# A change to a kernel

A Trainium2 kernel in raw Bass. Each change is traced through the code before it is run; then its result is given, and at the end why.

## The inputs

The reference program's inputs, by name, type and shape:

~~~text
L0_attn_h: float32 [2, 2048, 256]
L0_attn_gamma: float32 [256]
L0_attn_beta: float32 [256]
L0_attn_Wq: float32 [256, 1024]
L0_attn_bq: float32 [1024]
L0_attn_Wk: float32 [256, 1024]
L0_attn_bk: float32 [1024]
L0_attn_Wv: float32 [256, 1024]
L0_attn_bv: float32 [1024]
L0_attn_Wo: float32 [1024, 256]
L0_attn_bo: float32 [256]
L0_ffn_w_gate: int32 [768, 256]
L0_ffn_w_up: int32 [768, 256]
L0_ffn_w_down: int32 [256, 768]
~~~

## The kernel

This version passes the check below. Parts that the changes do not touch are left out, as marked.

~~~python
from contextlib import ExitStack
import concourse.bass as bass
from concourse import mybir
ALU = mybir.AluOpType
ACT = mybir.ActivationFunctionType
AX = mybir.AxisListType
F32 = mybir.dt.float32
F32R = mybir.dt.float32r
BF16 = mybir.dt.bfloat16
I32 = mybir.dt.int32
P = 128
BATCH, SEQ, DM = 2, 2048, 256
HEADS, DK = 16, 64
HALF = DK // 2
HID = 768
PAIRS = HEADS // 2
TT = SEQ // P
KC = DM // P
MC = HID // P
QKV = 3 * P
TG = 4
GROUPS = TT // TG
NB = 512
BLOCKS = SEQ // NB
OC = HEADS * DK // P
SCALE = DK ** -0.5
DEQ = 1.0 / 127.0
EPS = 1e-5
MASKED = -1e30
UNITS = [(b, j, max(0, j - 4 * b) * P) for b in range(BLOCKS) for j in range(4 * b + 4)]
NU = len(UNITS)
MUNITS = [(t, c, min(NB, (t + 1) * P - c * NB)) for t in range(TT) for c in range(t // 4 + 1)]
NM = len(MUNITS)
GU = 2
NG = NU // GU
AHEAD = 18
SLOTS = 5
CHUNKS = BATCH * GROUPS
TURNS = GROUPS * KC
STAT_TILES = [(TG * g, TG * (g + 1)) for g in range(GROUPS)] + [(TT, 2 * TT)]
def units_to(b):
    return sum(4 * a + 4 for a in range(b))
XUSE = {0: "R3", 1: "M1", 2: "R0", 3: "Q0", 4: "K0", 5: "M2", 6: "R1", 7: "Q1", 8: "K1", 9: "V0", 10: "Q2", 11: "M3",
        12: "R2", 13: "K2", 14: "V1", 15: "Q3", 16: "V2", 17: "K3", 18: "V3", 19: "M0"}
SUMMED = {g: int(x[1]) for g, x in XUSE.items() if x[0] == "R"}
TURN_M = {g: int(x[1]) for g, x in XUSE.items() if x[0] == "M"}
PIECE = {g: (int(x[1]), "QK".index(x[0])) for g, x in XUSE.items() if x[0] in "QK"}
VALUES = {g: int(x[1]) for g, x in XUSE.items() if x[0] == "V"}
EVICTED = {(g + 1) % NG: blk for g, blk in SUMMED.items()}
FIRST_MAXIMA = [range(4, 8), range(8, 12), range(12, 15), range(15, 18), range(18, 21), range(21, 24), range(24, 27),
                range(27, 31), range(31, 34), range(34, 37), range(37, 40)]
BLOCK_ENDS = [(units_to(b + 1) - 1) // GU for b in range(BLOCKS)]
HN_SPLIT = {1: 0, 4: 1, 8: 2, 12: 3}
FFN_SPLIT = {9: 0, 11: 1, 13: 2, 15: 3}
def postln_block_kernel(nc, h, gamma, beta, wqkv, bqk, bv, wo, bo, wgate_t, wup_t, wdown_t,
                        cos, sin, ident, masks, attn, hn_far, out):
    h, out = h.rearrange("b s d -> (b s) d"), out.rearrange("b s d -> (b s) d")
    with ExitStack() as ctx:
        def sb(name, shape, dt):
            return ctx.enter_context(nc.sbuf_tensor(name, shape, dt))
        def sem(name):
            return ctx.enter_context(nc.semaphore(name))
        cos_sb = sb("cos_sb", [P, SEQ], F32)
        sin_sb = sb("sin_sb", [P, SEQ], F32)
        id_f = sb("id_f", [P, P], F32)
        mask_b = sb("mask_b", [P, 4, P], BF16)
# ... lines 67 to 87 left out
        pause = sb("pause", [P, 1], F32)
        with ExitStack() as ctx_attn:
            def sba(name, shape, dt):
                return ctx_attn.enter_context(nc.sbuf_tensor(name, shape, dt))
            with nc.sbuf_tensor("hn_place", [P, 2, KC, SEQ], F32) as hn_place:
# ... lines 93 to 102 left out
            with nc.sbuf_tensor("qk1_place", [P, 2, KC, SEQ], F32) as qk1_place:
# ... lines 104 to 115 left out
        def split_sb(name, n):
            t = sb(name, [P, 2, n], F32R)
            return [t[:, 0, :], t[:, 1, :]]
        wo_raw = sb("wo_raw", [P, OC * DM], F32)
        silu_g = [wo_raw[:, 512 * i:512 * (i + 1)] for i in range(2)]
        hid_f = [wo_raw[:, 512 * i:512 * (i + 1)] for i in range(2, 4)]
        wo_raw = wo_raw[:, :]
        wo_hl = split_sb("wo_hl", OC * DM)
        wg_raw = sb("wg_raw", [P, KC * HID], I32)[:, :]
        wu_raw = sb("wu_raw", [P, KC * HID], I32)[:, :]
        wd_raw = sb("wd_raw", [P, MC * DM], I32)[:, :]
        wg_hl = split_sb("wg_hl", KC * HID)
        wu_hl = split_sb("wu_hl", KC * HID)
        wd_hl = split_sb("wd_hl", MC * DM)
        o_raw = sb("o_raw", [P, OC, 512], F32)
        o_t = split_sb("o_t", OC * 512)
        x1_t = split_sb("x1_t", KC * 512)
        hid_t = split_sb("hid_t", MC * 512)
        h_g = sb("h_g", [P, TG * DM], F32)[:, :]
        x1_keep = [sb(f"x1_keep{i}", [P, TG * DM], F32)[:, :] for i in range(2)]
        x1_g = sb("x1_g", [P, TG * DM], F32)[:, :]
        out_g = sb("out_g", [P, TG * DM], F32)[:, :]
        with ExitStack() as ctx_ps:
            s_ps = ctx_ps.enter_context(nc.psum_tensor("s_ps", [P, 4, NB], F32))
            m_ps = ctx_ps.enter_context(nc.psum_tensor("m_ps", [P, 2, NB], F32))
            o_ps = ctx_ps.enter_context(nc.psum_tensor("o_ps", [P, NB], F32))
            x_ps = ctx_ps.enter_context(nc.psum_tensor("x_ps", [P, NB], F32))
# ... lines 143 to 145 left out
        gu_ps = ctx.enter_context(nc.psum_tensor("gu_ps", [P, 4, 512], F32))
        y_ps = ctx.enter_context(nc.psum_tensor("y_ps", [P, TG * DM], F32))[:, :]
        z_ps = ctx.enter_context(nc.psum_tensor("z_ps", [P, TG * DM], F32))[:, :]
# ... lines 149 to 186 left out
        scored = sem("scored")
        exped = sem("exped")
        summed = sem("summed")
        pv_done = sem("pv_done")
        o_out = sem("o_out")
        r_done = sem("r_done")
        r_turned = sem("r_turned")
# ... lines 194 to 196 left out
        o_stored = sem("o_stored")
        wo_in = sem("wo_in")
        cw_in = sem("cw_in")
        hg_in = sem("hg_in")
        x_added = sem("x_added")
        x_kept = sem("x_kept")
        z_added = sem("z_added")
        cw_hi = sem("cw_hi")
        cw_lo = sem("cw_lo")
        o_in = sem("o_in")
        c_hi = sem("c_hi")
        c_lo = sem("c_lo")
# ... lines 209 to 212 left out
        out_rows = sem("out_rows")
        ln_stats = sem("ln_stats")
# ... lines 215 to 224 left out
        z_done = sem("z_done")
        tile_done = sem("tile_done")
        out_stored = sem("out_stored")
        FIRST, MIDDLE, SWITCH, LAST = "first", "middle", "switch", "last"
        def each_pair(engine, pair):
            pair(FIRST, 0, 0, 0, 0)
            with engine.Fori(0, PAIRS // 2 - 1) as two:
                pair(MIDDLE, two * 2 + 1, 1, two * 2 + 1, 0)
                pair(MIDDLE, two * 2 + 2, 0, two * 2 + 2, 0)
            pair(SWITCH, PAIRS - 1, 1, PAIRS - 1, 0)
            pair(MIDDLE, PAIRS, 0, 0, 1)
            with engine.Fori(0, PAIRS // 2 - 1) as two:
                pair(MIDDLE, two * 2 + (PAIRS + 1), 1, two * 2 + 1, 1)
                pair(MIDDLE, two * 2 + (PAIRS + 2), 0, two * 2 + 2, 1)
            pair(LAST, 2 * PAIRS - 1, 1, PAIRS - 1, 1)
        FINAL = 2 * PAIRS - 1
        def group_units(g):
            return range(GU * g, GU * g + GU)
# ... lines 243 to 249 left out
        def _(sp):
            def load_input(batch):
                for g in range(GROUPS):
                    r0 = batch * SEQ + g * TG * P
                    sp.dma_start(h_all[batch][:, TG * g:TG * (g + 1), :],
                                 h[r0:r0 + TG * P, :].rearrange("(t p) d -> p t d", p=P))\
                      .then_inc(h_in[batch * GROUPS + g], 16)
# ... lines 257 to 267 left out
            def load_o(rows):
                sp.dma_start(o_raw[:, :, :], attn[:, bass.ds(rows, NB)].rearrange("(k p) n -> p k n", p=P))\
                  .then_inc(o_in, 16)
            def load_h(rows):
                sp.dma_start(h_g.rearrange("p (t d) -> p t d", t=TG),
                             h[bass.ds(rows, TG * P), :].rearrange("(t p) d -> p t d", p=P)).then_inc(hg_in, 16)
            def store_out(rows):
                sp.dma_start(out[bass.ds(rows, TG * P), :].rearrange("(t p) d -> p t d", p=P),
                             out_g.rearrange("p (t d) -> p t d", t=TG)).then_inc(out_stored, 16)
# ... lines 277 to 282 left out
            def store_attn(it, head_rows, batch, blk):
                done = sp.snap(it * BLOCKS + (blk + 2))
                sp.wait_ge(normed, done)
                n0 = batch * SEQ + blk * NB
                sp.dma_start(attn[bass.ds(head_rows, P), n0:n0 + NB], o_n[:, :]).then_inc(o_stored, 16)
            def pair(kind, it, par, pr, batch):
                rows = sp.snap(pr * P)
                for g in range(NG):
# ... lines 291 to 307 left out
                    if g == 1 and kind is LAST:
# ... lines 309 to 314 left out
                        load_ffn(wd_raw, wdown_t, MC, cw_in)
                        sp.wait_ge(o_stored, 16 * BLOCKS * PAIRS + 16)
                        load_o(0)
                    if g in EVICTED and g != 1:
                        store_attn(it, rows, batch, EVICTED[g])
            load_input(0)
            for dst, src in ((id_f[:, :], ident), (gam[:, :], gamma), (bet[:, :], beta)):
                sp.dma_start(dst, src).then_inc(ln_in, 16)
            load_w(0)
            load_b(0, 0, 0)
# ... lines 325 to 338 left out
            for c in range(BLOCKS):
                here = slice(NB * c, NB * (c + 1))
                sp.wait_ge(a_affine, TURNS + KC * (c + 1))
                sp.dma_start(hn_far[:, :, here], hn_next[:, :, here]).then_inc(hn_stored, 16)
            each_pair(sp, pair)
            store_attn(FINAL, (PAIRS - 1) * P, 1, BLOCKS - 1)
            sp.wait_ge(o_stored, 16 * BLOCKS * 2 * PAIRS + 16)
            load_h(0)
            def load_chunk(c):
                sp.wait_ge(c_lo, c * OC)
                load_o(c * NB)
                sp.wait_ge(x_added, c)
                load_h(c * NB)
            load_chunk(1)
            load_chunk(2)
            for c in range(CHUNKS):
                if c + 3 < CHUNKS:
                    sp.wait_ge(c_lo, (c + 3) * OC)
                    load_o((c + 3) * NB)
                if c > 0:
                    sp.wait_ge(tile_done, c + 1)
                    store_out((c - 1) * NB)
                if c + 3 < CHUNKS:
                    sp.wait_ge(x_added, c + 3)
                    load_h((c + 3) * NB)
            sp.wait_ge(tile_done, CHUNKS + 1)
            store_out((CHUNKS - 1) * NB)
            sp.wait_ge(w_in, 48 * (BATCH * PAIRS + 1))
            sp.wait_ge(b_in, 32 * (BATCH * PAIRS + 1))
            sp.wait_ge(out_stored, 16 * BATCH * GROUPS + 16)
        @block.gpsimd
        def _(pool):
            pool.wait_ge(primed, 1)
            def next_rows(t):
                nc.gpsimd.tensor_scalar(h_all[1][:, t, :], h_all[1][:, t, :], mv[:, TT + t, 0:1],
                                        rstd[:, TT + t:TT + t + 1], ALU.subtract, ALU.mult).then_inc(next_norm, 1)
            def pair(kind, it, par, pr, batch):
                for u in range(NU):
                    blk, j, q0 = UNITS[u]
                    if j == 0 and blk > 0:
                        continue
                    pool.wait_ge(exped, it * NU + (u + 1))
                    if j <= 1 and (kind is not FIRST or blk >= 2):
                        pool.wait_ge(r_done, it * BLOCKS + (blk - 1))
                    for a in range(2):
                        sums = acc[:, blk % 2, a, q0:NB]
                        probs = pt[:, u % SLOTS, a, q0:NB]
                        if j == 0:
                            last = nc.gpsimd.tensor_tensor(acc[:, 0, a, 0:P], probs[:, 0:P],
                                                           ones_f[:, 0:1].broadcast_to([P, P]), ALU.mult)
                            if a == 1:
                                last.then_inc(summed, 1)
                        elif j == 1:
                            last = nc.gpsimd.tensor_tensor(sums, pt[:, (u - 1) % SLOTS, a, q0:NB], probs, ALU.add)
                            if a == 1:
                                last.then_inc(summed, 4 if blk > 0 else 3)
                        else:
                            pool.wait_ge(summed, it * (2 * NU) + (2 * u + a - 1))
                            nc.gpsimd.tensor_tensor(sums, sums, probs, ALU.add).then_inc(summed, 1)
            pool.wait_ge(a_rstd, len(STAT_TILES))
            for t in range(TT):
                next_rows(t)
            each_pair(pool, pair)
        @block.scalar
        def _(act):
# ... lines 404 to 441 left out
                two = 2 * (u % 2)
                nc.scalar.activation(pt[:, u % SLOTS, :, q0:NB], s_ps[:, two:two + 2, q0:NB], ACT.Exp, scale=SCALE)\
                  .then_inc(exped, 1)
            def attn_hi(c, k, first=False):
                act.wait_ge(o_in, c * 16 + 16)
                if not first:
                    act.wait_ge(y_done, c)
                nc.scalar.activation(o_t[0][:, 512 * k:512 * (k + 1)], o_raw[:, k, :], ACT.Copy).then_inc(c_hi, 1)
            def split_ffn(n):
                if n == 0:
                    act.wait_ge(wo_in, 16)
                else:
                    act.wait_ge(cw_in, 16 * n)
                dst, raw = ((wo_hl, wo_raw), (wg_hl, wg_raw), (wu_hl, wu_raw), (wd_hl, wd_raw))[n]
                nc.scalar.activation(dst[0], raw, ACT.Copy).then_inc(cw_hi, 1)
            def pair(kind, it, par, pr, batch):
                for g in range(NG):
# ... lines 459 to 474 left out
                            next_hi(HN_SPLIT[g], k)
                    if g in FFN_SPLIT and kind is LAST:
                        split_ffn(FFN_SPLIT[g])
            def affine(i):
                g, k = i // KC, i % KC
                act.wait_ge(a_turned, i + 1)
                if i >= 2:
                    act.wait_ge(a_lo, i - 1)
                nc.scalar.activation(hn_f[i % 2], a_bank[i % 2], ACT.Identity,
                                     bias=bet[:, k:k + 1], scale=gam[:, k:k + 1]).then_inc(a_affine, 1)
                act.wait_ge(a_affine, i + 1)
                nc.scalar.activation(hn[:, 0, k, NB * g:NB * (g + 1)], hn_f[i % 2], ACT.Copy).then_inc(a_hi, 1)
# ... lines 487 to 491 left out
            def next_hi(c, k):
                act.wait_ge(hn_in[c], 16)
                nc.scalar.activation(hn[:, 0, k, NB * c:NB * (c + 1)], hn_back[:, k, NB * c:NB * (c + 1)], ACT.Copy)\
                  .then_inc(a_hi, 1)
            def raw(c):
                for a in range(2):
                    piece_raw(0, c, a, 0, c % 2, first=(c == 0))
# ... lines 499 to 527 left out
            def root(n):
                act.wait_ge(ln_eps, n + 1)
                nc.scalar.activation(ln_dev[:, :], ln_mv[:, :, 1], ACT.Sqrt).then_inc(ln_std, 1)
            def x1_in(c, keep, kept_before=True):
                for k in range(KC):
                    act.wait_ge(x_turned, c * KC + (k + 1))
                    nc.scalar.activation(x1_t[0][:, 512 * k:512 * (k + 1)], gu_bank[2 + k], ACT.Copy).then_inc(x_hi, 1)
                if kept_before:
                    act.wait_ge(z_added, c)
                nc.scalar.activation(x1_keep[keep], x1_g, ACT.Copy).then_inc(x_kept, 1)
            def hidden(c, ahead):
                for m in range(MC + 1):
                    if m < MC:
                        act.wait_ge(gate_up, c * MC + (m + 1))
                        if m >= 2:
                            act.wait_ge(hid_done, c * MC + (m - 1))
                        nc.scalar.activation(silu_g[m % 2], gu_bank[2 - 2 * (m % 2)], ACT.Silu, scale=DEQ)\
                          .then_inc(silu_done, 1)
                    if m >= 1:
                        act.wait_ge(hid_done, c * MC + m)
                        nc.scalar.activation(hid_t[0][:, 512 * (m - 1):512 * m], hid_f[(m - 1) % 2], ACT.Copy)\
                          .then_inc(hid_hi, 1)
                    if ahead and m < MC:
                        attn_hi(c + 2, m)
                if ahead:
                    for k in range(MC, OC):
                        attn_hi(c + 2, k)
            def cycle(c, par, ahead, last=False):
                hidden(c, ahead)
                if not last:
                    x1_in(c + 1, 1 - par)
                    root(c * 2 + 1)
                if ahead:
                    root(c * 2 + 2)
            act.wait_ge(pv_done, 2 * PAIRS * NG)
            act.wait_ge(summed, 2 * PAIRS * 2 * NU)
            act.wait_ge(r_done, 2 * PAIRS * BLOCKS)
            for k in range(OC):
                attn_hi(0, k, True)
            for k in range(OC):
                attn_hi(1, k)
            root(0)
            x1_in(0, 0, False)
            hidden(0, True)
            root(1)
            x1_in(1, 1, False)
            root(2)
            with act.Fori(0, (CHUNKS - 4) // 2) as two:
                cycle(two * 2 + 1, 1, True)
                cycle(two * 2 + 2, 0, True)
            cycle(CHUNKS - 3, 1, True)
            cycle(CHUNKS - 2, 0, False)
            cycle(CHUNKS - 1, 1, False, True)
            root(2 * CHUNKS - 2)
            root(2 * CHUNKS - 1)
        @block.vector
        def _(dve):
            nc.vector.memset(mz[:, :, :], 0.0).then_inc(normed, 1)
# ... lines 586 to 664 left out
            def piece_lo(n, c, a, par):
                here = slice(NB * c, NB * (c + 1))
                dve.wait_ge(qk_hi, n * (2 * BLOCKS) + (2 * c + a + 1))
                nc.vector.tensor_tensor(qk[par][:, 2 + a, here], qc[:, c % 2, a, :], qk[par][:, a, here].bitcast(F32),
                                        ALU.subtract).then_inc(qk_lo, 1)
            def turn_sums(n, blk):
                dve.wait_ge(r_done, n * BLOCKS + (blk + 1))
                nc.vector.transpose(r_t[:, :], x_ps[:, :]).then_inc(r_turned, 1)
            def invert(n, blk):
                dve.wait_ge(r_turned, n * BLOCKS + (blk + 1))
                nc.vector.reciprocal(r_i[:, :], r_t[:, :].rearrange("p (c i) -> p c i", i=32)[:, :, 0])\
                  .then_inc(r_inv, 1)
                dve.wait_ge(r_inv, n * BLOCKS + (blk + 1))
                nc.vector.transpose(r_b[:, :], r_i[:, :].unsqueeze(2).broadcast_to([P, NB // 32, 32])).then_inc(r_back, 1)
            def divide(n, blk):
                dve.wait_ge(r_back, n * BLOCKS + (blk + 1))
                dve.wait_ge(o_out, n * BLOCKS + (blk + 1))
                dve.wait_ge(o_stored, (n * BLOCKS + blk) * 16 + 16)
                nc.vector.tensor_tensor(o_n[:, :], o_sum[:, :], r_b[:, :], ALU.mult).then_inc(normed, 1)
            def attn_lo(c, k):
                dve.wait_ge(c_hi, c * OC + (k + 1))
                nc.vector.tensor_tensor(o_t[1][:, 512 * k:512 * (k + 1)], o_raw[:, k, :],
                                        o_t[0][:, 512 * k:512 * (k + 1)].bitcast(F32), ALU.subtract).then_inc(c_lo, 1)
            def split_ffn(n):
                dst, raw = ((wo_hl, wo_raw), (wg_hl, wg_raw), (wu_hl, wu_raw), (wd_hl, wd_raw))[n]
                dve.wait_ge(cw_hi, n + 1)
                nc.vector.tensor_tensor(dst[1], raw, dst[0].bitcast(F32), ALU.subtract).then_inc(cw_lo, 1)
# ... lines 692 to 718 left out
                        piece_lo(it + 1, *PIECE[g - 2], 1 - par)
                    if g in FFN_SPLIT and kind is LAST:
                        split_ffn(FFN_SPLIT[g])
            def rest(i):
                g, k = i // KC, i % KC
                dve.wait_ge(a_hi, i + 1)
                nc.vector.tensor_tensor(hn[:, 1, k, 512 * g:512 * (g + 1)], hn_f[i % 2],
                                        hn[:, 0, k, 512 * g:512 * (g + 1)].bitcast(F32), ALU.subtract)\
                  .then_inc(a_lo, 1)
# ... lines 728 to 739 left out
            def remainders(c):
                for a in range(2):
                    piece_lo(0, c, a, 0)
# ... lines 743 to 779 left out
            remainders(2)
            remainders(3)
            each_pair(dve, pair)
            turn_sums(FINAL, BLOCKS - 1)
            invert(FINAL, BLOCKS - 1)
            divide(FINAL, BLOCKS - 1)
            def norm(x, n, rows_done):
                for t in range(TG):
                    nc.vector.bn_stats(ln_stat[:, t, :], x[:, t * DM:(t + 1) * DM]).then_inc(ln_stats, 1)
                dve.wait_ge(ln_stats, n * (2 * TG + 1) + TG)
                nc.vector.memset(pause[:, :], 0.0).then_inc(ln_stats, 1)
                for t in range(TG):
                    nc.vector.bn_aggr(ln_mv[:, t, :], ln_stat[:, t, :]).then_inc(ln_stats, 1)
                dve.wait_ge(ln_stats, n * (2 * TG + 1) + (2 * TG + 1))
                nc.vector.tensor_scalar(ln_mv[:, :, 1], ln_mv[:, :, 1], EPS, None, ALU.add).then_inc(ln_eps, 1)
                dve.wait_ge(ln_std, n + 1)
                nc.vector.reciprocal(ln_inv[:, :], ln_dev[:, :]).then_inc(ln_rstd, 1)
                dve.wait_ge(ln_rstd, n + 1)
                for t in range(TG):
                    nc.vector.tensor_scalar(x[:, t * DM:(t + 1) * DM], x[:, t * DM:(t + 1) * DM],
                                            ln_mv[:, t, 0:1], ln_inv[:, t:t + 1],
                                            ALU.subtract, ALU.mult).then_inc(rows_done, 1)
            def add_residual(c, first=False):
                dve.wait_ge(hg_in, c * 16 + 16)
                dve.wait_ge(y_done, c + 1)
                if not first:
                    dve.wait_ge(x_kept, c)
                    dve.wait_ge(x_turned, c * KC)
                nc.vector.scalar_tensor_tensor(x1_g, h_g, 2.0, y_ps, ALU.mult, ALU.add).then_inc(x_added, 1)
            def first_norm(c, n):
                dve.wait_ge(x_added, c + 1)
                x3 = x1_g.rearrange("p (t d) -> p t d", t=TG)
                nc.vector.tensor_tensor(x3, x3, bo_sb[:, :].unsqueeze(1).broadcast_to([P, TG, DM]),
                                        ALU.add).then_inc(x_biased, 1)
                dve.wait_ge(x_biased, c + 1)
                norm(x1_g, n, ln_rows)
            def x1_lo(c):
                for k in range(KC):
                    dve.wait_ge(x_hi, c * KC + (k + 1))
                    nc.vector.tensor_tensor(x1_t[1][:, 512 * k:512 * (k + 1)], gu_bank[2 + k],
                                            x1_t[0][:, 512 * k:512 * (k + 1)].bitcast(F32), ALU.subtract)\
                      .then_inc(x_lo, 1)
            def hidden(c, ahead):
                for m in range(MC + 1):
                    if m < MC:
                        dve.wait_ge(silu_done, c * MC + (m + 1))
                        if m >= 2:
                            dve.wait_ge(hid_hi, c * MC + (m - 1))
                            dve.wait_ge(hid_lo, c * MC + (m - 1))
                        nc.vector.scalar_tensor_tensor(hid_f[m % 2], gu_bank[3 - 2 * (m % 2)], DEQ,
                                                       silu_g[m % 2], ALU.mult, ALU.mult).then_inc(hid_done, 1)
                    if m >= 1:
                        dve.wait_ge(hid_hi, c * MC + m)
                        nc.vector.tensor_tensor(hid_t[1][:, 512 * (m - 1):512 * m], hid_f[(m - 1) % 2],
                                                hid_t[0][:, 512 * (m - 1):512 * m].bitcast(F32), ALU.subtract)\
                          .then_inc(hid_lo, 1)
                    if ahead and m < MC:
                        attn_lo(c + 2, m)
                if ahead:
                    for k in range(MC, OC):
                        attn_lo(c + 2, k)
            def second_norm(c, par, n):
                dve.wait_ge(z_done, c + 1)
                dve.wait_ge(x_kept, c + 1)
                dve.wait_ge(out_stored, c * 16 + 16)
                nc.vector.scalar_tensor_tensor(out_g, z_ps, DEQ, x1_keep[par], ALU.mult, ALU.add).then_inc(z_added, 1)
                dve.wait_ge(z_added, c + 2)
                norm(out_g, n, out_rows)
                dve.wait_ge(out_rows, c * TG + TG)
                nc.vector.memset(pause[:, :], 0.0).then_inc(tile_done, 1)
            def cycle(c, par, ahead):
                hidden(c, ahead)
                x1_lo(c + 1)
                second_norm(c - 1, 1 - par, c * 2 + 1)
                if ahead:
                    add_residual(c + 2)
                    first_norm(c + 2, c * 2 + 2)
            for k in range(OC):
                attn_lo(0, k)
            add_residual(0, True)
            for k in range(OC):
                attn_lo(1, k)
            first_norm(0, 0)
            x1_lo(0)
            add_residual(1)
            hidden(0, True)
            first_norm(1, 1)
            x1_lo(1)
            add_residual(2)
            first_norm(2, 2)
            with dve.Fori(0, (CHUNKS - 4) // 2) as two:
                cycle(two * 2 + 1, 1, True)
                cycle(two * 2 + 2, 0, True)
            cycle(CHUNKS - 3, 1, True)
            cycle(CHUNKS - 2, 0, False)
            hidden(CHUNKS - 1, False)
            second_norm(CHUNKS - 2, 0, 2 * CHUNKS - 2)
            second_norm(CHUNKS - 1, 1, 2 * CHUNKS - 1)
        @block.tensor
        def _(pe):
            def product(dst, lhs, rhs, first=True, last=True):
                nc.tensor.matmul(dst, lhs[0], rhs[0], start=first, stop=False)
                nc.tensor.matmul(dst, lhs[1], rhs[0], start=False, stop=False)
                return nc.tensor.matmul(dst, lhs[0], rhs[1], start=False, stop=last)
# ... lines 884 to 955 left out
            def weigh(kind, it, par, g):
                for u in group_units(g):
                    blk, j, q0 = UNITS[u]
                    n = 4 * blk + 4
                    pe.wait_ge(exped, it * NU + (u + 1))
                    if j == 0:
                        pe.wait_ge(v_done, it * BLOCKS + (blk + 1))
                        if blk > 0 or kind is not FIRST:
                            pe.wait_ge(o_out, it * BLOCKS + blk)
                    for a, rows in enumerate(halves):
                        last = nc.tensor.matmul(o_ps[rows, q0:NB], v[par][:, j, rows], pt[:, u % SLOTS, a, q0:NB],
                                                start=(j == 0), stop=(j == n - 1), skip_group_check=True)
                last.then_inc(pv_done, 1)
            def sums(it, blk):
                pe.wait_ge(summed, it * (2 * NU) + 2 * units_to(blk + 1))
                for a, rows in enumerate(halves):
                    last = nc.tensor.matmul(x_ps[rows, :], ones_f[:, :], acc[:, blk % 2, a, :], start=True, stop=True)
                last.then_inc(r_done, 1)
# ... lines 974 to 1056 left out
            pe.wait_ge(cos_done, 8)
            pe.wait_ge(v_done, 4)
            each_pair(pe, pair)
            weigh(LAST, FINAL, 1, NG - 1)
            pe.wait_ge(r_turned, FINAL * BLOCKS + 3)
            sums(FINAL, BLOCKS - 1)
            def project_out(c):
                for t in range(TG):
                    for k in range(OC):
                        last = product(y_ps[:, t * DM:(t + 1) * DM],
                                       [x[:, 512 * k + t * P:512 * k + (t + 1) * P] for x in o_t],
                                       [x[:, k * DM:(k + 1) * DM] for x in wo_hl], first=(k == 0), last=(k == OC - 1))
                last.then_inc(y_done, 1)
            def turn_x1(c):
                pe.wait_ge(ln_rows, c * TG + TG)
                for k in range(KC):
                    for t in range(TG):
                        last = nc.tensor.transpose(gu_bank[2 + k][:, t * P:(t + 1) * P],
                                                   x1_g[:, t * DM + k * P:t * DM + (k + 1) * P], id_f[:, :])
                    last.then_inc(x_turned, 1)
            def ffn_up(c, first=False):
                pe.wait_ge(x_lo, c * KC + KC)
                for m in range(MC):
                    if not first or m >= 2:
                        pe.wait_ge(hid_done, c * MC + (m - 1))
                    for dst, w in ((gu_bank[2 - 2 * (m % 2)], wg_hl), (gu_bank[3 - 2 * (m % 2)], wu_hl)):
                        for k in range(KC):
                            last = product(dst, [x[:, k * HID + m * P:k * HID + (m + 1) * P] for x in w],
                                           [x[:, 512 * k:512 * (k + 1)] for x in x1_t],
                                           first=(k == 0), last=(k == KC - 1))
                    last.then_inc(gate_up, 1)
            def ffn_down(c):
                pe.wait_ge(hid_lo, c * MC + MC)
                pe.wait_ge(z_added, c + 1)
                for t in range(TG):
                    for m in range(MC):
                        last = product(z_ps[:, t * DM:(t + 1) * DM],
                                       [x[:, 512 * m + t * P:512 * m + (t + 1) * P] for x in hid_t],
                                       [x[:, m * DM:(m + 1) * DM] for x in wd_hl], first=(m == 0), last=(m == MC - 1))
                last.then_inc(z_done, 1)
            def next_turn(c):
                pe.wait_ge(hid_done, c * MC + (MC - 1))
                turn_x1(c + 1)
            def next_out(c):
                pe.wait_ge(c_lo, c * OC + 3 * OC)
                pe.wait_ge(x_added, c + 2)
                project_out(c + 2)
            def cycle(c, ahead):
                ffn_up(c)
                next_turn(c)
                if ahead:
                    next_out(c)
                ffn_down(c)
            pe.wait_ge(cw_lo, 4)
            pe.wait_ge(maxed, 2 * PAIRS * NM)
            pe.wait_ge(c_lo, OC)
            project_out(0)
            pe.wait_ge(c_lo, 2 * OC)
            pe.wait_ge(x_added, 1)
            project_out(1)
            turn_x1(0)
            ffn_up(0, True)
            next_out(0)
            next_turn(0)
            ffn_down(0)
            with pe.Fori(0, CHUNKS - 3) as c:
                cycle(c + 1, True)
            cycle(CHUNKS - 2, False)
            ffn_up(CHUNKS - 1)
            ffn_down(CHUNKS - 1)
_INS = ["h", "gamma", "beta", "wqkv", "bqk", "bv", "wo", "bo", "wgate_t", "wup_t", "wdown_t",
        "cos", "sin", "ident", "masks"]
def kernel(L0_attn_h, L0_attn_gamma, L0_attn_beta, L0_attn_Wq, L0_attn_bq, L0_attn_Wk, L0_attn_bk,
           L0_attn_Wv, L0_attn_bv, L0_attn_Wo, L0_attn_bo, L0_ffn_w_gate, L0_ffn_w_up, L0_ffn_w_down):
    import ml_dtypes
    import numpy as np
    import concourse.bacc as bacc
    from concourse.bass_utils import run_bass_kernel_spmd
    theta = np.float32(1.0) / np.float32(10000.0) ** (np.arange(0, DK, 2, dtype=np.float32) / np.float32(DK))
    angle = np.arange(SEQ, dtype=np.float32)[:, None] * theta[None, :].astype(np.float32)
    rows = np.concatenate([angle.T] * 4)
    sign = np.where(np.arange(P)[:, None] % DK < HALF, np.float32(-1), np.float32(1))
    eye = np.eye(P, dtype=np.float32)
    r, k = np.arange(P)[:, None] % DK, np.arange(P)[None, :]
    masks = [np.where(later, np.float32(MASKED), np.float32(0))
             for later in (k > r, k > r + DK, r > k, r + DK > k)]
    def with_first(a, n):
        return np.concatenate([a, a[..., :n]], axis=-1)
    bqk = with_first(np.stack([L0_attn_bq, L0_attn_bk]), P).reshape(2, PAIRS + 1, P).transpose(1, 2, 0)
    arrays = {
        "h": L0_attn_h, "gamma": np.reshape(L0_attn_gamma, (KC, P)).T, "beta": np.reshape(L0_attn_beta, (KC, P)).T,
        "wqkv": with_first(np.stack([L0_attn_Wq, L0_attn_Wk, L0_attn_Wv]), P),
        "bqk": bqk, "bv": with_first(L0_attn_bv, P),
        "wo": L0_attn_Wo, "bo": L0_attn_bo,
        "wgate_t": np.transpose(L0_ffn_w_gate), "wup_t": np.transpose(L0_ffn_w_up),
        "wdown_t": np.transpose(L0_ffn_w_down),
        "cos": np.cos(rows).astype(np.float32), "sin": (np.sin(rows) * sign).astype(np.float32), "ident": eye,
        "masks": np.concatenate(masks + [np.concatenate([eye[:DK, :DK]] * 2)], axis=1).astype(ml_dtypes.bfloat16),
    }
    arrays = {n: np.ascontiguousarray(a) for n, a in arrays.items()}
    nc = bacc.Bacc("TRN2", target_bir_lowering=False, num_devices=1)
    args = [nc.dram_tensor(f"in_{n}", arrays[n].shape, mybir.dt.from_np(arrays[n].dtype),
                           kind="ExternalInput").ap() for n in _INS]
    attn = nc.dram_tensor("attn", (HEADS * DK, BATCH * SEQ), F32, kind="Internal").ap()
    hn_far = nc.dram_tensor("hn_far", (P, KC, SEQ), F32, kind="Internal").ap()
    out = nc.dram_tensor("out", (BATCH, SEQ, DM), F32, kind="ExternalOutput").ap()
    postln_block_kernel(nc, *args, attn, hn_far, out)
    r = run_bass_kernel_spmd(nc, [{f"in_{n}": arrays[n] for n in _INS}], core_ids=[0])
    return r.results[0]["out"]
~~~

## The check

Each version is built for the chip and then run in the instruction-level simulator with its race detector on. The run must end, and the outputs must be finite and agree with the reference within bounds. A version can fail by a data race, a semaphore race, a deadlock, NaN or inf, wrong values, a read of memory that it has not written, or a refusal by the build. The simulator fills memory that was never written with NaN and refuses most reads of bytes that still belong to an earlier tile.

## Change 1, to the kernel above

~~~diff
--- before.py
+++ after.py
@@ -36,7 +36,9 @@
 AHEAD = 18
 SLOTS = 5
 CHUNKS = BATCH * GROUPS
+HALF_TILES = TG // 2
 TURNS = GROUPS * KC
+EARLY = 4
 STAT_TILES = [(TG * g, TG * (g + 1)) for g in range(GROUPS)] + [(TT, 2 * TT)]
 def units_to(b):
     return sum(4 * a + 4 for a in range(b))
@@ -51,7 +53,8 @@
                 range(27, 31), range(31, 34), range(34, 37), range(37, 40)]
 BLOCK_ENDS = [(units_to(b + 1) - 1) // GU for b in range(BLOCKS)]
 HN_SPLIT = {1: 0, 4: 1, 8: 2, 12: 3}
-FFN_SPLIT = {9: 0, 11: 1, 13: 2, 15: 3}
+FFN_SPLIT = {5: 0, 7: 1, 9: 2, 11: 3}
+OUT_SPLIT = {g: range(g - 12, g - 11) for g in range(12, 20)}
 def postln_block_kernel(nc, h, gamma, beta, wqkv, bqk, bv, wo, bo, wgate_t, wup_t, wdown_t,
                         cos, sin, ident, masks, attn, hn_far, out):
     h, out = h.rearrange("b s d -> (b s) d"), out.rearrange("b s d -> (b s) d")
@@ -60,6 +63,8 @@
             return ctx.enter_context(nc.sbuf_tensor(name, shape, dt))
         def sem(name):
             return ctx.enter_context(nc.semaphore(name))
+        with nc.sbuf_tensor("o_first_hi", [P, OC * NB], F32R) as o_first_hi:
+            pass
         cos_sb = sb("cos_sb", [P, SEQ], F32)
         sin_sb = sb("sin_sb", [P, SEQ], F32)
         id_f = sb("id_f", [P, P], F32)
@@ -121,6 +126,9 @@
         hid_f = [wo_raw[:, 512 * i:512 * (i + 1)] for i in range(2, 4)]
         wo_raw = wo_raw[:, :]
         wo_hl = split_sb("wo_hl", OC * DM)
+        with nc.sbuf_tensor("o_first_lo", [P, OC * NB], F32R) as o_first_lo:
+            pass
+        o_first = [o_first_hi[:, :], o_first_lo[:, :]]
         wg_raw = sb("wg_raw", [P, KC * HID], I32)[:, :]
         wu_raw = sb("wu_raw", [P, KC * HID], I32)[:, :]
         wd_raw = sb("wd_raw", [P, MC * DM], I32)[:, :]
@@ -129,11 +137,11 @@
         wd_hl = split_sb("wd_hl", MC * DM)
         o_raw = sb("o_raw", [P, OC, 512], F32)
         o_t = split_sb("o_t", OC * 512)
+        h_g = sb("h_g", [P, TG * DM], F32)[:, :]
+        x1_g = sb("x1_g", [P, TG * DM], F32)[:, :]
         x1_t = split_sb("x1_t", KC * 512)
+        x1_keep = [sb(f"x1_keep{i}", [P, TG * DM], F32)[:, :] for i in range(2)]
         hid_t = split_sb("hid_t", MC * 512)
-        h_g = sb("h_g", [P, TG * DM], F32)[:, :]
-        x1_keep = [sb(f"x1_keep{i}", [P, TG * DM], F32)[:, :] for i in range(2)]
-        x1_g = sb("x1_g", [P, TG * DM], F32)[:, :]
         out_g = sb("out_g", [P, TG * DM], F32)[:, :]
         with ExitStack() as ctx_ps:
             s_ps = ctx_ps.enter_context(nc.psum_tensor("s_ps", [P, 4, NB], F32))
@@ -317,6 +325,9 @@
                         load_o(0)
                     if g in EVICTED and g != 1:
                         store_attn(it, rows, batch, EVICTED[g])
+                    if g == NG - 1 and kind is LAST:
+                        sp.wait_ge(c_lo, OC)
+                        load_o(NB)
             load_input(0)
             for dst, src in ((id_f[:, :], ident), (gam[:, :], gamma), (bet[:, :], beta)):
                 sp.dma_start(dst, src).then_inc(ln_in, 16)
@@ -341,16 +352,15 @@
                 sp.wait_ge(a_affine, TURNS + KC * (c + 1))
                 sp.dma_start(hn_far[:, :, here], hn_next[:, :, here]).then_inc(hn_stored, 16)
             each_pair(sp, pair)
+            sp.wait_ge(scored, 2 * PAIRS * NU)
+            load_h(0)
             store_attn(FINAL, (PAIRS - 1) * P, 1, BLOCKS - 1)
-            sp.wait_ge(o_stored, 16 * BLOCKS * 2 * PAIRS + 16)
-            load_h(0)
-            def load_chunk(c):
-                sp.wait_ge(c_lo, c * OC)
-                load_o(c * NB)
-                sp.wait_ge(x_added, c)
-                load_h(c * NB)
-            load_chunk(1)
-            load_chunk(2)
+            sp.wait_ge(x_added, 1)
+            load_h(NB)
+            sp.wait_ge(c_lo, 2 * OC)
+            load_o(2 * NB)
+            sp.wait_ge(x_added, 2)
+            load_h(2 * NB)
             for c in range(CHUNKS):
                 if c + 3 < CHUNKS:
                     sp.wait_ge(c_lo, (c + 3) * OC)
@@ -361,11 +371,15 @@
                 if c + 3 < CHUNKS:
                     sp.wait_ge(x_added, c + 3)
                     load_h((c + 3) * NB)
-            sp.wait_ge(tile_done, CHUNKS + 1)
-            store_out((CHUNKS - 1) * NB)
+            for t in range(0, TG, HALF_TILES):
+                sp.wait_ge(tile_done, CHUNKS + 1 + t // HALF_TILES)
+                r0 = (CHUNKS - 1) * NB + t * P
+                sp.dma_start(out[r0:r0 + HALF_TILES * P, :].rearrange("(t p) d -> p t d", p=P),
+                             out_g[:, t * DM:(t + HALF_TILES) * DM].rearrange("p (t d) -> p t d", t=HALF_TILES))\
+                  .then_inc(out_stored, 16)
             sp.wait_ge(w_in, 48 * (BATCH * PAIRS + 1))
             sp.wait_ge(b_in, 32 * (BATCH * PAIRS + 1))
-            sp.wait_ge(out_stored, 16 * BATCH * GROUPS + 16)
+            sp.wait_ge(out_stored, 16 * (CHUNKS + 1) + 16)
         @block.gpsimd
         def _(pool):
             pool.wait_ge(primed, 1)
@@ -442,11 +456,11 @@
                 two = 2 * (u % 2)
                 nc.scalar.activation(pt[:, u % SLOTS, :, q0:NB], s_ps[:, two:two + 2, q0:NB], ACT.Exp, scale=SCALE)\
                   .then_inc(exped, 1)
-            def attn_hi(c, k, first=False):
+            def attn_hi(c, k, dst=o_t):
                 act.wait_ge(o_in, c * 16 + 16)
-                if not first:
+                if dst is o_t:
                     act.wait_ge(y_done, c)
-                nc.scalar.activation(o_t[0][:, 512 * k:512 * (k + 1)], o_raw[:, k, :], ACT.Copy).then_inc(c_hi, 1)
+                nc.scalar.activation(dst[0][:, 512 * k:512 * (k + 1)], o_raw[:, k, :], ACT.Copy).then_inc(c_hi, 1)
             def split_ffn(n):
                 if n == 0:
                     act.wait_ge(wo_in, 16)
@@ -475,6 +489,10 @@
                             next_hi(HN_SPLIT[g], k)
                     if g in FFN_SPLIT and kind is LAST:
                         split_ffn(FFN_SPLIT[g])
+                    if g in OUT_SPLIT and kind is LAST:
+                        for k in OUT_SPLIT[g]:
+                            act.wait_ge(cw_lo, 4)
+                            attn_hi(0, k, o_first)
             def affine(i):
                 g, k = i // KC, i % KC
                 act.wait_ge(a_turned, i + 1)
@@ -536,6 +554,9 @@
                     act.wait_ge(z_added, c)
                 nc.scalar.activation(x1_keep[keep], x1_g, ACT.Copy).then_inc(x_kept, 1)
             def hidden(c, ahead):
+                if ahead is not None:
+                    for k in range(EARLY):
+                        attn_hi(ahead, k)
                 for m in range(MC + 1):
                     if m < MC:
                         act.wait_ge(gate_up, c * MC + (m + 1))
@@ -547,39 +568,33 @@
                         act.wait_ge(hid_done, c * MC + m)
                         nc.scalar.activation(hid_t[0][:, 512 * (m - 1):512 * m], hid_f[(m - 1) % 2], ACT.Copy)\
                           .then_inc(hid_hi, 1)
-                    if ahead and m < MC:
-                        attn_hi(c + 2, m)
-                if ahead:
-                    for k in range(MC, OC):
-                        attn_hi(c + 2, k)
-            def cycle(c, par, ahead, last=False):
+                    if ahead is not None and EARLY + m < OC:
+                        attn_hi(ahead, EARLY + m)
+            def cycle(c, par, ahead=None):
                 hidden(c, ahead)
-                if not last:
-                    x1_in(c + 1, 1 - par)
-                    root(c * 2 + 1)
-                if ahead:
+                x1_in(c + 1, 1 - par)
+                root(c * 2 + 1)
+                if ahead is not None:
                     root(c * 2 + 2)
-            act.wait_ge(pv_done, 2 * PAIRS * NG)
-            act.wait_ge(summed, 2 * PAIRS * 2 * NU)
-            act.wait_ge(r_done, 2 * PAIRS * BLOCKS)
-            for k in range(OC):
-                attn_hi(0, k, True)
-            for k in range(OC):
-                attn_hi(1, k)
             root(0)
             x1_in(0, 0, False)
-            hidden(0, True)
+            act.wait_ge(pv_done, 2 * PAIRS * NG)
+            act.wait_ge(r_done, 2 * PAIRS * BLOCKS)
+            act.wait_ge(o_stored, 16 * BLOCKS * 2 * PAIRS + 16)
+            hidden(0, 1)
             root(1)
+            for k in range(OC):
+                attn_hi(2, k)
             x1_in(1, 1, False)
             root(2)
             with act.Fori(0, (CHUNKS - 4) // 2) as two:
-                cycle(two * 2 + 1, 1, True)
-                cycle(two * 2 + 2, 0, True)
-            cycle(CHUNKS - 3, 1, True)
-            cycle(CHUNKS - 2, 0, False)
-            cycle(CHUNKS - 1, 1, False, True)
-            root(2 * CHUNKS - 2)
-            root(2 * CHUNKS - 1)
+                cycle(two * 2 + 1, 1, two * 2 + 3)
+                cycle(two * 2 + 2, 0, two * 2 + 4)
+            cycle(CHUNKS - 3, 1, CHUNKS - 1)
+            cycle(CHUNKS - 2, 0)
+            hidden(CHUNKS - 1, None)
+            for n in range(2 * CHUNKS - 2, 2 * CHUNKS + 1):
+                root(n)
         @block.vector
         def _(dve):
             nc.vector.memset(mz[:, :, :], 0.0).then_inc(normed, 1)
@@ -681,10 +696,11 @@
                 dve.wait_ge(o_out, n * BLOCKS + (blk + 1))
                 dve.wait_ge(o_stored, (n * BLOCKS + blk) * 16 + 16)
                 nc.vector.tensor_tensor(o_n[:, :], o_sum[:, :], r_b[:, :], ALU.mult).then_inc(normed, 1)
-            def attn_lo(c, k):
+            def attn_lo(c, k, dst=o_t):
+                here = slice(512 * k, 512 * (k + 1))
                 dve.wait_ge(c_hi, c * OC + (k + 1))
-                nc.vector.tensor_tensor(o_t[1][:, 512 * k:512 * (k + 1)], o_raw[:, k, :],
-                                        o_t[0][:, 512 * k:512 * (k + 1)].bitcast(F32), ALU.subtract).then_inc(c_lo, 1)
+                nc.vector.tensor_tensor(dst[1][:, here], o_raw[:, k, :], dst[0][:, here].bitcast(F32), ALU.subtract)\
+                  .then_inc(c_lo, 1)
             def split_ffn(n):
                 dst, raw = ((wo_hl, wo_raw), (wg_hl, wg_raw), (wu_hl, wu_raw), (wd_hl, wd_raw))[n]
                 dve.wait_ge(cw_hi, n + 1)
@@ -719,6 +735,9 @@
                         piece_lo(it + 1, *PIECE[g - 2], 1 - par)
                     if g in FFN_SPLIT and kind is LAST:
                         split_ffn(FFN_SPLIT[g])
+                    if g in OUT_SPLIT and kind is LAST:
+                        for k in OUT_SPLIT[g]:
+                            attn_lo(0, k, o_first)
             def rest(i):
                 g, k = i // KC, i % KC
                 dve.wait_ge(a_hi, i + 1)
@@ -780,22 +799,20 @@
             remainders(2)
             remainders(3)
             each_pair(dve, pair)
-            turn_sums(FINAL, BLOCKS - 1)
-            invert(FINAL, BLOCKS - 1)
-            divide(FINAL, BLOCKS - 1)
-            def norm(x, n, rows_done):
-                for t in range(TG):
+            def norm(x, n, rows_done, before=None, tiles=range(TG)):
+                before, count = n * (2 * TG + 1) if before is None else before, len(tiles)
+                for t in tiles:
                     nc.vector.bn_stats(ln_stat[:, t, :], x[:, t * DM:(t + 1) * DM]).then_inc(ln_stats, 1)
-                dve.wait_ge(ln_stats, n * (2 * TG + 1) + TG)
+                dve.wait_ge(ln_stats, before + count)
                 nc.vector.memset(pause[:, :], 0.0).then_inc(ln_stats, 1)
-                for t in range(TG):
+                for t in tiles:
                     nc.vector.bn_aggr(ln_mv[:, t, :], ln_stat[:, t, :]).then_inc(ln_stats, 1)
-                dve.wait_ge(ln_stats, n * (2 * TG + 1) + (2 * TG + 1))
+                dve.wait_ge(ln_stats, before + (2 * count + 1))
                 nc.vector.tensor_scalar(ln_mv[:, :, 1], ln_mv[:, :, 1], EPS, None, ALU.add).then_inc(ln_eps, 1)
                 dve.wait_ge(ln_std, n + 1)
                 nc.vector.reciprocal(ln_inv[:, :], ln_dev[:, :]).then_inc(ln_rstd, 1)
                 dve.wait_ge(ln_rstd, n + 1)
-                for t in range(TG):
+                for t in tiles:
                     nc.vector.tensor_scalar(x[:, t * DM:(t + 1) * DM], x[:, t * DM:(t + 1) * DM],
                                             ln_mv[:, t, 0:1], ln_inv[:, t:t + 1],
                                             ALU.subtract, ALU.mult).then_inc(rows_done, 1)
@@ -820,6 +837,9 @@
                                             x1_t[0][:, 512 * k:512 * (k + 1)].bitcast(F32), ALU.subtract)\
                       .then_inc(x_lo, 1)
             def hidden(c, ahead):
+                if ahead is not None:
+                    for k in range(EARLY):
+                        attn_lo(ahead, k)
                 for m in range(MC + 1):
                     if m < MC:
                         dve.wait_ge(silu_done, c * MC + (m + 1))
@@ -833,11 +853,8 @@
                         nc.vector.tensor_tensor(hid_t[1][:, 512 * (m - 1):512 * m], hid_f[(m - 1) % 2],
                                                 hid_t[0][:, 512 * (m - 1):512 * m].bitcast(F32), ALU.subtract)\
                           .then_inc(hid_lo, 1)
-                    if ahead and m < MC:
-                        attn_lo(c + 2, m)
-                if ahead:
-                    for k in range(MC, OC):
-                        attn_lo(c + 2, k)
+                    if ahead is not None and EARLY + m < OC:
+                        attn_lo(ahead, EARLY + m)
             def second_norm(c, par, n):
                 dve.wait_ge(z_done, c + 1)
                 dve.wait_ge(x_kept, c + 1)
@@ -847,34 +864,50 @@
                 norm(out_g, n, out_rows)
                 dve.wait_ge(out_rows, c * TG + TG)
                 nc.vector.memset(pause[:, :], 0.0).then_inc(tile_done, 1)
-            def cycle(c, par, ahead):
+            def last_norm(half):
+                c, before = CHUNKS - 1, (2 * CHUNKS - 1) * (2 * TG + 1)
+                tiles = range(HALF_TILES * half, HALF_TILES * (half + 1))
+                here = slice(tiles[0] * DM, (tiles[-1] + 1) * DM)
+                dve.wait_ge(z_done, c + 1 + half)
+                if half == 0:
+                    dve.wait_ge(x_kept, c + 1)
+                    dve.wait_ge(out_stored, c * 16 + 16)
+                nc.vector.scalar_tensor_tensor(out_g[:, here], z_ps[:, here], DEQ, x1_keep[c % 2][:, here],
+                                               ALU.mult, ALU.add).then_inc(z_added, 1)
+                dve.wait_ge(z_added, c + 2 + half)
+                norm(out_g, 2 * CHUNKS - 1 + half, out_rows, before + half * (2 * HALF_TILES + 1), tiles)
+                dve.wait_ge(out_rows, c * TG + HALF_TILES * (half + 1))
+                nc.vector.memset(pause[:, :], 0.0).then_inc(tile_done, 1)
+            def cycle(c, par, ahead=None):
                 hidden(c, ahead)
                 x1_lo(c + 1)
                 second_norm(c - 1, 1 - par, c * 2 + 1)
-                if ahead:
+                if ahead is not None:
                     add_residual(c + 2)
                     first_norm(c + 2, c * 2 + 2)
+            add_residual(0, True)
+            first_norm(0, 0)
+            turn_sums(FINAL, BLOCKS - 1)
+            invert(FINAL, BLOCKS - 1)
+            divide(FINAL, BLOCKS - 1)
+            x1_lo(0)
+            hidden(0, 1)
+            add_residual(1)
+            first_norm(1, 1)
             for k in range(OC):
-                attn_lo(0, k)
-            add_residual(0, True)
-            for k in range(OC):
-                attn_lo(1, k)
-            first_norm(0, 0)
-            x1_lo(0)
-            add_residual(1)
-            hidden(0, True)
-            first_norm(1, 1)
+                attn_lo(2, k)
             x1_lo(1)
             add_residual(2)
             first_norm(2, 2)
             with dve.Fori(0, (CHUNKS - 4) // 2) as two:
-                cycle(two * 2 + 1, 1, True)
-                cycle(two * 2 + 2, 0, True)
-            cycle(CHUNKS - 3, 1, True)
-            cycle(CHUNKS - 2, 0, False)
-            hidden(CHUNKS - 1, False)
+                cycle(two * 2 + 1, 1, two * 2 + 3)
+                cycle(two * 2 + 2, 0, two * 2 + 4)
+            cycle(CHUNKS - 3, 1, CHUNKS - 1)
+            cycle(CHUNKS - 2, 0)
+            hidden(CHUNKS - 1, None)
             second_norm(CHUNKS - 2, 0, 2 * CHUNKS - 2)
-            second_norm(CHUNKS - 1, 1, 2 * CHUNKS - 1)
+            last_norm(0)
+            last_norm(1)
         @block.tensor
         def _(pe):
             def product(dst, lhs, rhs, first=True, last=True):
@@ -1057,14 +1090,11 @@
             pe.wait_ge(cos_done, 8)
             pe.wait_ge(v_done, 4)
             each_pair(pe, pair)
-            weigh(LAST, FINAL, 1, NG - 1)
-            pe.wait_ge(r_turned, FINAL * BLOCKS + 3)
-            sums(FINAL, BLOCKS - 1)
-            def project_out(c):
+            def project_out(c, src=o_t):
                 for t in range(TG):
                     for k in range(OC):
                         last = product(y_ps[:, t * DM:(t + 1) * DM],
-                                       [x[:, 512 * k + t * P:512 * k + (t + 1) * P] for x in o_t],
+                                       [x[:, 512 * k + t * P:512 * k + (t + 1) * P] for x in src],
                                        [x[:, k * DM:(k + 1) * DM] for x in wo_hl], first=(k == 0), last=(k == OC - 1))
                 last.then_inc(y_done, 1)
             def turn_x1(c):
@@ -1085,7 +1115,7 @@
                                            [x[:, 512 * k:512 * (k + 1)] for x in x1_t],
                                            first=(k == 0), last=(k == KC - 1))
                     last.then_inc(gate_up, 1)
-            def ffn_down(c):
+            def ffn_down(c, halves_done=False):
                 pe.wait_ge(hid_lo, c * MC + MC)
                 pe.wait_ge(z_added, c + 1)
                 for t in range(TG):
@@ -1093,7 +1123,8 @@
                         last = product(z_ps[:, t * DM:(t + 1) * DM],
                                        [x[:, 512 * m + t * P:512 * m + (t + 1) * P] for x in hid_t],
                                        [x[:, m * DM:(m + 1) * DM] for x in wd_hl], first=(m == 0), last=(m == MC - 1))
-                last.then_inc(z_done, 1)
+                    if t == TG - 1 or halves_done and t == HALF_TILES - 1:
+                        last.then_inc(z_done, 1)
             def next_turn(c):
                 pe.wait_ge(hid_done, c * MC + (MC - 1))
                 turn_x1(c + 1)
@@ -1107,23 +1138,25 @@
                 if ahead:
                     next_out(c)
                 ffn_down(c)
-            pe.wait_ge(cw_lo, 4)
             pe.wait_ge(maxed, 2 * PAIRS * NM)
             pe.wait_ge(c_lo, OC)
-            project_out(0)
+            project_out(0, o_first)
+            weigh(LAST, FINAL, 1, NG - 1)
+            pe.wait_ge(r_turned, FINAL * BLOCKS + 3)
+            sums(FINAL, BLOCKS - 1)
+            turn_x1(0)
+            ffn_up(0, True)
             pe.wait_ge(c_lo, 2 * OC)
             pe.wait_ge(x_added, 1)
             project_out(1)
-            turn_x1(0)
-            ffn_up(0, True)
+            ffn_down(0)
+            next_turn(0)
             next_out(0)
-            next_turn(0)
-            ffn_down(0)
             with pe.Fori(0, CHUNKS - 3) as c:
                 cycle(c + 1, True)
             cycle(CHUNKS - 2, False)
             ffn_up(CHUNKS - 1)
-            ffn_down(CHUNKS - 1)
+            ffn_down(CHUNKS - 1, True)
 _INS = ["h", "gamma", "beta", "wqkv", "bqk", "bv", "wo", "bo", "wgate_t", "wup_t", "wdown_t",
         "cos", "sin", "ident", "masks"]
 def kernel(L0_attn_h, L0_attn_gamma, L0_attn_beta, L0_attn_Wq, L0_attn_bq, L0_attn_Wk, L0_attn_bk,
~~~

### Trace

1. The hunks, in order.
- Constants: `HALF_TILES = 2`, `EARLY = 4`. `FFN_SPLIT` moves to groups 5, 7, 9, 11. `OUT_SPLIT` maps groups 12..19 to k = 0..7.
- `o_first_hi` is opened and closed before `cos_sb`; `o_first_lo` is opened and closed after `wo_hl`.
- `h_g` and `x1_g` move ahead of `x1_t`.
- SP: `load_o(NB)` inside LAST, `load_h(0)` after `scored`, `o_stored` wait removed, last store halved.
- ScalarE: first-chunk splits inside LAST, `hidden` takes a chunk number, waits moved, 17 roots.
- VectorE: `norm` takes tiles, `last_norm` is new, final-block division moved after `first_norm(0, 0)`.
- TensorE: `project_out(0, o_first)` goes ahead of the last `weigh`; chunk order and `z_done` halves change.

2. Bytes of `o_first_hi`: 8·512·4 = 16384 per partition. `cos_sb` and `sin_sb` are 8192 each, so it covers exactly these two. Could a rotation still read them? ScalarE writes after `act.wait_ge(cw_lo, 4)`, and VectorE reaches that in LAST group 11. VectorE is strict FIFO and rotation for pair 15 belongs to pair 14. The cosine and `pair` lines are partly left out; the printed `next pair` index `it + 1` gives LAST no successor to rotate.

3. Bytes of `o_first_lo`: 16384, over `wg_raw`, `wu_raw`, `wd_raw` (6144 each, 18432). Their last reads are the `split_ffn` calls for n = 1 to 3. ScalarE waits `cw_lo` 4, raises `c_hi`, and VectorE's `attn_lo` waits `c_hi`. All readers are finished before the first write. The loads were waited for through `cw_in`.

4. Does `project_out(0, o_first)` see its weights without the removed `cw_lo` wait? `pe.wait_ge(c_lo, OC)` needs 8 increments, each behind `c_hi`, each behind `cw_lo` 4. `wo_hl` is complete. k runs 0..7 over groups 12..19, so exactly 8 increments arrive.

5. PSUM: `s_ps` is banks 0-3, `m_ps` 4-5, `o_ps` 6, `x_ps` 7; after `ctx_ps` closes, `gu_ps` is 0-3, `y_ps` 4-5, `z_ps` 6-7. `project_out(0)` writes banks 4-5 behind `maxed`. `weigh` then uses bank 6 and `sums` bank 7. `turn_x1(0)` writes gu banks 2 and 3, the old scores: `weigh` of group 19 waited for `exped` of units 38 and 39. `ffn_down(0)` writes 6-7 behind `hid_lo` 6, which VectorE raises after `turn_sums` and after `divide` waited for `o_out`. No collision.

6. Can the new order before the last `weigh` lock? TensorE waits for `c_lo` 8. ScalarE group 12 waits for VectorE group 11, which waits for ScalarE group 11 (`cw_hi` 4). Groups 12..19 pair `attn_hi` with `attn_lo`. Neither printed part needs the group 19 `weigh`. The end-of-pair eviction is left out, but it can only follow `each_pair`, after the splits. Then `root(0)` waits for `ln_eps` 1: `add_residual(0)` needs `y_done` 1 and `hg_in` 16, and SP issues `load_h(0)` before `store_attn(FINAL...)`, so the division need not precede it. VectorE's norm waits for ScalarE's root, which waits at most for TensorE's `weigh`. No cycle.

7. Chunk 0 and 1 afterwards. ScalarE waits `o_stored` 16·4·16+16 = 1040, met by SP's final store after `divide`. `hidden(0, 1)`: k 0..3 early, k 4..7 for m 0..3, on both engines. `attn_hi(1, k)` needs `o_in` 32 (SP loaded at group 19 after `c_lo` 8) and `y_done` 1. `project_out(1)` needs `c_lo` 16 and `x_added` 1. `add_residual(1)` needs `y_done` 2, `x_kept` 1, `x_turned` 2 and `hg_in` 32. `attn_hi(2, k)` needs `o_in` 48, issued after `c_lo` 16, and `y_done` 2. TensorE then has `ln_rows` 8 for `turn_x1(1)`, and `c_lo` 24 with `x_added` 2 for `project_out(2)`. Each is met.

8. Middle trip c = 3: both engines split chunk 5; `next_out(3)` waits `c_lo` 48 = 6·8 and projects chunk 5. At c = 5 chunk 7 is split: `c_lo` 64. c = 6 and 7 pass `None`. Roots: 0, 1, 2, then 3..10 in the loop, 11 and 12 in cycle 5, 13 in cycle 6, then 14, 15, 16. Norms: 14 is `second_norm(6)`, 15 and 16 are the halves. They agree.

9. Was SP's removed `o_stored` wait needed for `load_o` of batch 1? `load_o(2 * NB)` waits `c_lo` 16, which follows ScalarE's wait for 1040. Chunks 4 to 7 are later still. `load_o(NB)` reads batch 0, covered by the wait for 16·32+16 at group 1.

10. `last_norm`: `before` is 15·9 = 135; half 0 adds 2+1+2 = 5, half 1 starts at 140 and waits 142 and 145. `z_done` 8 then 9; `z_added` 9 then 10; `out_rows` 30 then 32. EPS is added to all four variances, but half 1 recomputes tiles 2 and 3 before its own add, and tiles 0 and 1 are no longer used. Half 0 reads bank 6 (columns 0..511) while TensorE writes bank 7. `tile_done` 9 and 10 match the SP waits. Half 0's store reads columns that half 1 does not write. `out_stored` totals 16 + 7·16 + 2·16 = 160 = 16·9+16.

11. Bank 2/3 reuse: `next_turn(0)` waits `hid_done` 5, so m = 4 has been read from banks 2/3; m = 5 sits in 0/1. ScalarE's silu read precedes `hid_done` through `silu_done`.

12. Attention aliases: from the base after `ctx_attn`, `h_g` starts at 8192+16384+18432+36864+16384+32768 = 129024 and `x1_g` at 133120. What lay there is in left-out lines. `h_g` is written after `scored` 640; `x1_g` after `y_done` 1, when the last `weigh`, the final sums, the last block's eviction, division and store, and pending GpSimd adds may still be open. That is right if they cover query/key storage and wrong if they reach `pt`, `acc` or `v[1]`. `x1_t` and `x1_keep` wait for `x_turned`, behind the last `weigh` and `sums`, since matmuls complete in order; the division may still be running. The four weight splits also start at group 5 instead of 9, over buffers whose layout is not printed. Nothing printed shows a live reader.

13. The printed counts, waits, banks and new overlays all close. The riskiest access is the early `load_h(0)` and `x1_g` write; the printed closers are `sp.wait_ge(scored, 2 * PAIRS * NU)` and `dve.wait_ge(y_done, c + 1)`, with the layout unseen. The forecast is a pass, with a data race as the remaining risk.

Verdict before the run: it passes the check (chance of passing: 77 in 100).

### Result

The version failed with a semaphore race.

~~~text
SemaphoreRace: Activation (I-6072) waits for semaphore $162 cw_in >= 16, which can be met by SP (I-877) (incremented it to 16) and also by SP (I-879) (incremented it to 48): on hardware the wait may pass after either.
~~~

## Trying a fix

The message names ScalarE's `act.wait_ge(cw_in, 16 * n)` at n = 1. Its 16 can come from SP's I-877, but I-879 takes the same semaphore to 48. `split_ffn` needs three weight loads, counted 16, 32 and 48; the printed `load_ffn(wd_raw, wdown_t, MC, cw_in)` is likely I-879. No printed wait separates their completions, so a partial count does not identify `wg_raw`. The same form of wait sits at n = 2, which waits for 32. The new `FFN_SPLIT` moves n = 1 from LAST group 11 to group 7; there nothing printed orders the wait behind all three loads, while group 11 came after them. A repair can count every load in flight. Waiting for 48 at each n above 0 does that and keeps the early splits; waits between the loads on SP would hold its queue.

~~~diff
--- before.py
+++ after.py
@@ -466,5 +466,5 @@
                     act.wait_ge(wo_in, 16)
                 else:
-                    act.wait_ge(cw_in, 16 * n)
+                    act.wait_ge(cw_in, 48)
                 dst, raw = ((wo_hl, wo_raw), (wg_hl, wg_raw), (wu_hl, wu_raw), (wd_hl, wd_raw))[n]
                 nc.scalar.activation(dst[0], raw, ACT.Copy).then_inc(cw_hi, 1)
~~~

At 48 no increment of the three loads is left uncounted, so neither n = 1 nor n = 2 can pass on the wrong load. SP issues the last of them in LAST group 1, before its `o_stored` wait, and nothing printed makes it depend on ScalarE group 7, so no deadlock is expected. The remaining risk is a hidden overlap in the unprinted layout: `h_g`, `x1_g` or the earlier weight splits over live attention storage. A pass is the likelier outcome. Chance of passing: 76 in 100.

The patched version passed the check.

The run confirms that asking for 48 removes the reported race and that no second fault fails the check; the patched version was not run on a chip. The patch cures the fault. The gate and up splits now wait for the down weights too. Which load is I-879 was marked as likely, and it rests on left-out lines. So does the statement that group 11 came after all three loads, which was put too firmly: no single printed wait shows it. No other place to mend shows in the printed lines.

## Why change 1 failed

The deciding rule is the Trainium skill's DMA page: a DMA's increment of 16 is made of separate engine completions, and two DMAs in flight on one semaphore can fill each other's count. A chip could therefore pass the first wait on `cw_in` with part of `wg_raw` not landed and split stale bytes. That is real harm (not run). Before the change the splits for n = 1 and 2 stood in groups 11 and 13, and that version passed the check. The order that kept all three loads ahead of those waits would have to be read in part from left-out lines.

The trace in hindsight. Step 3 stopped short: "The loads were waited for through `cw_in`." For the overlay `o_first_lo` that holds, because the wait for 48 comes before its first write. But the trace never asked whether a smaller threshold shows that the first split's own load has landed, or which DMAs can supply it. Step 12 noted that the splits "start at group 5 instead of 9", but asked only about buffer layout.

The printed code was enough for the suspicion: `load_ffn(wd_raw, wdown_t, MC, cw_in)` beside a wait of `16 * n` for n up to 3 shows one semaphore shared by several loads.

The false step is step 13's statement that the printed waits all close: the wait for 16 does not. The remaining risk it named, a data race with the early `h_g` and `x1_g` writes as the riskiest accesses, was not what the first run reported, and the patched version passed with those writes in place.

To carry over. When a change moves a wait on a semaphore shared by several DMAs earlier, check which of them can be in flight at that point. An increment that the wait does not count is safe if it is ordered after the wait or after the increments that the wait counts. If it can be in flight at that point and is ordered after neither, the wait must count it too, or the loads need separate semaphores or a wait between them.
